# Last group's output rows: work split across the engines, with per-row stores

A Trainium2 kernel in raw Bass, reviewed for correctness before it was run.

## The reference

~~~python
import numpy as np
import jax
import jax.numpy as jnp
def _softmax(x, axis=-1):
    return jax.nn.softmax(x, axis=axis)
def _gelu(x):
    return jax.nn.gelu(x, approximate=True)
def _silu(x):
    return jax.nn.silu(x)
def _sigmoid(x):
    return jax.nn.sigmoid(x)
def _layernorm(x, axis=-1, eps=1e-05):
    m = jnp.mean(x, axis=axis, keepdims=True)
    v = jnp.var(x, axis=axis, keepdims=True)
    return (x - m) / jnp.sqrt(v + eps)
def _scatter_add(tgt, idx, src, axis=0):
    return tgt.at[idx].add(src)
def _segment_sum(src, seg, n):
    return jax.ops.segment_sum(src, seg, n)
kernel_name = 'mk_adaln_ffn_d1_seqx_r8_eb8bde'
def setup_inputs(seed: int=0):
    np.random.seed(seed)
    _w = jnp.asarray
    def _rec_inputs():
        import jax
        import jax.numpy as jnp
        _rk = jax.random.key(seed)
        x = -1.394e-06 + 0.9999 * jax.random.normal(jax.random.fold_in(_rk, 1), (128, 32, 256), jnp.float32)
        _lenS = 32 - jax.random.randint(jax.random.fold_in(_rk, 7), (128,), 0, max(1, 32 // 4) + 1, jnp.int32)
        _lenS2 = 32 - jax.random.randint(jax.random.fold_in(_rk, 8), (128,), 0, max(1, 32 // 4) + 1, jnp.int32)
        cond_2048 = -0.00499425 + 1.0058 * jax.random.normal(jax.random.fold_in(_rk, 11), (128, 256), jnp.float32)
        return (x, cond_2048)
    x, cond_2048 = _rec_inputs()
    def _L0_cond_setup():
        import jax, jax.numpy as jnp
        import numpy as np
        B, T, D = (16, 128, 256)
        key = jax.random.key(seed)
        k0, k1, k2, k3 = jax.random.split(key, 4)
        scale = 1.0 / np.sqrt(D)
        return {'initial_state': jax.random.normal(k0, (B, D), jnp.float32), 'inputs': jax.random.normal(k1, (B, T, D), jnp.float32), 'W_ih': jax.random.normal(k2, (D, 3 * D), jnp.float32) * scale, 'W_hh': jax.random.normal(k3, (D, 3 * D), jnp.float32) * scale, 'b_ih': jnp.zeros((3 * D,), jnp.float32), 'b_hh': jnp.zeros((3 * D,), jnp.float32)}
    _L0_cond_all = _L0_cond_setup()
    _L0_cond_in = {k: v for k, v in _L0_cond_all.items() if k in ('W_ih', 'W_hh', 'b_ih', 'b_hh')}
    del _L0_cond_all
    def _L0_ffn_setup():
        import jax, jax.numpy as jnp
        import numpy as np
        GROUP_SIZE = 64
        def ternary_quant(w_fp32, g=GROUP_SIZE):
            w = w_fp32.astype(jnp.bfloat16)
            w_g = w.reshape(-1, g)
            scale = jnp.clip(jnp.mean(jnp.abs(w_g), axis=-1, keepdims=True), 1e-08, None)
            q = jnp.clip(jnp.round(w_g / scale), -1, 1)
            w_hat = (q * scale).reshape(w.shape)
            return w + jax.lax.stop_gradient(w_hat - w)
        def rms_norm(x):
            eps = jnp.finfo(x.dtype).eps.astype(jnp.float32)
            xf = x.astype(jnp.float32)
            inv = jax.lax.rsqrt(jnp.mean(xf * xf, axis=-1, keepdims=True) + eps)
            return (xf * inv).astype(x.dtype)
        key = jax.random.key(seed)
        k1, k2, k3 = jax.random.split(key, 3)
        B, S, D = (2, 256, 256)
        H = 4 * D
        x = jax.random.normal(k1, (B, S, D), dtype=jnp.float32).astype(jnp.bfloat16)
        w_gate_up = jax.random.normal(k2, (2 * H, D), dtype=jnp.float32) * 0.02
        w_proj = jax.random.normal(k3, (D, H), dtype=jnp.float32) * 0.02
        return {'x': x, 'w_gate_up': w_gate_up, 'w_proj': w_proj}
    _L0_ffn_all = _L0_ffn_setup()
    _L0_ffn_in = {k: v for k, v in _L0_ffn_all.items() if k in ('w_gate_up', 'w_proj')}
    del _L0_ffn_all
    return {'x': x, 'cond_2048': cond_2048, 'L0_cond_W_ih': _L0_cond_in['W_ih'], 'L0_cond_W_hh': _L0_cond_in['W_hh'], 'L0_cond_b_ih': _L0_cond_in['b_ih'], 'L0_cond_b_hh': _L0_cond_in['b_hh'], 'L0_ffn_w_gate_up': _L0_ffn_in['w_gate_up'], 'L0_ffn_w_proj': _L0_ffn_in['w_proj']}
def reference(x, cond_2048, L0_cond_W_ih, L0_cond_W_hh, L0_cond_b_ih, L0_cond_b_hh, L0_ffn_w_gate_up, L0_ffn_w_proj):
    import jax
    import jax.numpy as jnp
    def _L0_cond_ref(initial_state, inputs, W_ih, W_hh, b_ih, b_hh):
        import jax, jax.numpy as jnp
        import numpy as np
        B, T, D = (16, 128, 256)
        def cell(h, x):
            gi = x @ W_ih + b_ih
            gh = h @ W_hh + b_hh
            i_r, i_z, i_n = jnp.split(gi, 3, axis=-1)
            h_r, h_z, h_n = jnp.split(gh, 3, axis=-1)
            r = jax.nn.sigmoid(i_r + h_r)
            z = jax.nn.sigmoid(i_z + h_z)
            n = jnp.tanh(i_n + r * h_n)
            h_new = (1.0 - z) * n + z * h
            return (h_new, h_new)
        xs = jnp.swapaxes(inputs, 0, 1)
        _, hs = jax.lax.scan(cell, initial_state, xs)
        return jnp.swapaxes(hs, 0, 1)
    def _L0_ffn_ref(x, w_gate_up, w_proj):
        import jax, jax.numpy as jnp
        import numpy as np
        GROUP_SIZE = 64
        def ternary_quant(w_fp32, g=GROUP_SIZE):
            w = w_fp32.astype(jnp.bfloat16)
            w_g = w.reshape(-1, g)
            scale = jnp.clip(jnp.mean(jnp.abs(w_g), axis=-1, keepdims=True), 1e-08, None)
            q = jnp.clip(jnp.round(w_g / scale), -1, 1)
            w_hat = (q * scale).reshape(w.shape)
            return w + jax.lax.stop_gradient(w_hat - w)
        def rms_norm(x):
            eps = jnp.finfo(x.dtype).eps.astype(jnp.float32)
            xf = x.astype(jnp.float32)
            inv = jax.lax.rsqrt(jnp.mean(xf * xf, axis=-1, keepdims=True) + eps)
            return (xf * inv).astype(x.dtype)
        wq_gu = ternary_quant(w_gate_up)
        gu = jnp.einsum('bsd,hd->bsh', x, wq_gu)
        gate, up = jnp.split(gu, 2, axis=-1)
        h = jax.nn.silu(gate) * up
        hn = rms_norm(h)
        wq_p = ternary_quant(w_proj)
        return jnp.einsum('bsh,dh->bsd', hn, wq_p)
    x = x + _L0_ffn_ref(_L0_cond_ref(cond_2048, x, L0_cond_W_ih, L0_cond_W_hh, L0_cond_b_ih, L0_cond_b_hh), L0_ffn_w_gate_up, L0_ffn_w_proj)
    return x
_drawn_inputs = setup_inputs
def setup_inputs(seed=0):
    import zlib
    import numpy as np
    out = dict(_drawn_inputs(seed))
    spreads = {'L0_cond_b_ih': (0.0, 0.1), 'L0_cond_b_hh': (0.0, 0.1)}
    factors = {}
    for name, (base, spread) in spreads.items():
        noise = np.random.default_rng([zlib.crc32(name.encode()), seed]).standard_normal(out[name].shape)
        drawn = base * np.exp(spread * noise) if base else spread * noise
        out[name] = jnp.asarray(drawn.astype(out[name].dtype))
    for name, factor in factors.items():
        out[name] = (out[name] * factor).astype(out[name].dtype)
    return out
~~~

## The kernel before

This version passed the check below.

Parts that the change does not touch are left out, as marked.

~~~python
from contextlib import ExitStack
import concourse.bass as bass
from concourse import mybir
ALU = mybir.AluOpType
ACT = mybir.ActivationFunctionType
F32 = mybir.dt.float32
F32R = mybir.dt.float32r
BF16 = mybir.dt.bfloat16
P = 128
KD = 2
GS = 4
QG = 64
EPS = 2.0 ** -23
RING = 4
LEAD = 8
SR = 12
XR = 24
PE_BEFORE = [["C6", "G0", "in", "C7", "U0", "G1", "S", "n"], ["G2", "U2", "in", "D0"],
             ["G4", "U4", "in", "D2"], ["G6", "U6", "in", "G7", "D4", "U7"]]
PE_AFTER = [["U1"], ["n", "G3", "U3", "D1"], ["n", "G5", "U5", "D3"], ["n", "D5"]]
PE_ONSET = [["G0", "in", "U0"], ["n", "G1", "U1"]]
PE_SECOND = [["G2", "U2", "in", "D0"], ["n", "G3", "D1", "U3"]]
PE_THIRD = [["G4", "U4", "in", "D2"], ["n", "G5", "D3", "U5"]]
PE_FIRST = [["G6", "U6", "in", "G7", "U7"], ["n", "D4", "D5"]]
PE_LAST = [["G6", "U6", "G7", "D4", "U7"], ["D5"]]
PE_ALONE = ["G0", "U0", "C6", "G1", "U1", "G2", "C7", "U2", "S", "G3", "U3", "G4", "D0", "D1", "U4", "D2", "G5",
            "U5", "D3", "G6", "U6", "D4", "G7", "U7", "D5"]
PE_END = ["G0", "C6", "U0", "G1", "U1", "C7", "G2", "U2", "S", "G3", "U3", "G4", "D0", "D1", "U4", "D2", "G5",
# ... lines 29 to 31 left out
def gru_ffn(nc, x, x_t, cond, cond_t, w_ih, w_hh, b_ih, b_hh, w_gate_up_t, w_proj_t, out):
    B, T, D = x.shape
    H = w_proj_t.shape[0]
    HT = H // P
    NG = T // GS
    G3 = 3 * D
    assert B == P and D == KD * P and HT == 8 and w_gate_up_t.shape[1] == 2 * H and GS == 4
    with ExitStack() as ctx:
        def sb(name, shape, dt=F32):
            return ctx.enter_context(nc.sbuf_tensor(name, shape, dt))
        def psum(name, shape):
            return ctx.enter_context(nc.psum_tensor(name, shape, F32))
        def sem(name):
            return ctx.enter_context(nc.semaphore(name))
        ps_rz = psum("ps_rz", [P, 512])
        ps_n = psum("ps_n", [P, 512])
        ps_ffn = psum("ps_ffn", [P, 3, 512])
        ps_out = psum("ps_out", [P, GS, D])
        ps_t = psum("ps_t", [P, 512])
        ps_hT = ps_t[:, 0:D].rearrange("p (k b) -> p k b", k=KD)
        ps_sq = ps_t[:, D:D + GS]
        x_ring = sb("x_ring", [P, XR, D])
        xT_all = sb("xT_all", [P, KD, T, P])
        cT = sb("cT", [P, KD, P])
# ... lines 56 to 67 left out
        table = sb("table", [P, 1])
        rz = sb("rz", [P, 2 * D])
        r_hn = sb("r_hn", [P, D])
        n_pre = sb("n_pre", [P, D])
# ... lines 72 to 89 left out
        ms = sb("ms", [P, GS])
        inv = sb("inv", [P, GS])
        minus_half = sb("minus_half", [P, GS])
        o_st = sb("o_st", [P, GS, D])
        wi, wh = (work[:, 4 * i:4 * i + 3, :].rearrange("p j c -> p (j c)")
                  .rearrange("p (k n) -> p k n", k=KD) for i in range(2))
        raw = x_ring[:].rearrange("p t d -> p (t d)")
        wgu = raw[:, 0:KD * 2 * H].rearrange("p (k n) -> p k n", k=KD)
        wpj = raw[:, KD * 2 * H:KD * 2 * H + HT * D].rearrange("p (j d) -> p j d", j=HT)
        q_diff, q_mag = (o_st[:, 2 * i:2 * i + 2, :].rearrange("p a c -> p (a c)").bitcast(BF16)
                         .rearrange("p (a c) -> p a c", a=2) for i in range(2))
        b_rows = xT_all[0:2, 0, LEAD:LEAD + 12, :].rearrange("p t b -> p (t b)")
        b_all = b_rows[:, 2 * D:6 * D]
        b_hi = hid_lo[0:2, 0:2, :].rearrange("p j c -> p (j c)")
        N_IN, RZ, N_HID = slice(0, D), slice(D, 3 * D), slice(3 * D, 4 * D)
        def both_n(rows):
            return rows.rearrange("p (g d) -> p g d", d=D)[:, 0:4:3, :]
        GATES = (slice(0, D), slice(2 * D, G3), slice(D, 2 * D))
        bias_part = work[:, 3, :]
        ld_x0, ld_x1, ld_x2, ld_x4, ld_xr, ld_x, ld_c, ld_cT, ld_b = (
            sem(n) for n in ("ld_x0", "ld_x1", "ld_x2", "ld_x4", "ld_xr", "ld_x", "ld_c", "ld_cT", "ld_b"))
        ld_wi, ld_wh = ([sem(f"{n}_{gate}") for gate in "rnz"] for n in ("ld_wi", "ld_wh"))
        ld_bias_n, ld_bias_rz = sem("ld_bias_n"), sem("ld_bias_rz")
        ld_w = [sem(f"ld_w{i}") for i in range(6)]
        zeroed, consts, warm_ok = sem("zeroed"), sem("consts"), sem("warm_ok")
        wi_hi_ok, wi_ok, wh_hi_ok, wh_ok = sem("wi_hi_ok"), sem("wi_ok"), sem("wh_hi_ok"), sem("wh_ok")
        b_zero_ok, b_sum_ok, b_hi_ok, b_split_ok = (sem(n) for n in ("b_zero_ok", "b_sum_ok", "b_hi_ok", "b_split_ok"))
        bias_ok = sem("bias_ok")
        q_sum = sem("q_sum")
        q_abs_ok, q_sign_ok, q_mean_ok = sem("q_abs_ok"), sem("q_sign_ok"), sem("q_mean_ok")
        q_scale_ok, q_diff_ok, q_keep_ok = sem("q_scale_ok"), sem("q_diff_ok"), sem("q_keep_ok")
        q_mag_ok, q_kept_ok, q_signed_ok, q_w_ok = (
            sem(n) for n in ("q_mag_ok", "q_kept_ok", "q_signed_ok", "q_w_ok"))
        r_sum, rz_sum, n_sum, hT = sem("r_sum"), sem("rz_sum"), sem("n_sum"), sem("hT")
        r_ok, rz_ok, n_ok, h_hi, x_hi = (sem(n) for n in ("r_ok", "rz_ok", "n_ok", "h_hi", "x_hi"))
        x_lo_early, c_lo = sem("x_lo_early"), sem("c_lo")
        rz_seed, n_seed = sem("rz_seed"), sem("n_seed")
        h_left, hT_left, h_hi_left, h_lo_left = (sem(n) for n in ("h_left", "hT_left", "h_hi_left", "h_lo_left"))
        wh_z_ok = sem("wh_z_ok")
        r_hn_ok, n_pre_ok, zh_ok, zm_n_ok, h_ok, h_lo, x_lo = (
            sem(n) for n in ("r_hn_ok", "n_pre_ok", "zh_ok", "zm_n_ok", "h_ok", "h_lo", "x_lo"))
        gate, up = sem("gate"), sem("up")
        sg_ok, hid_hi_ok, hid_sq_ok = sem("sg_ok"), sem("hid_hi_ok"), sem("hid_sq_ok")
        gsg_ok, hid_ok, hid_lo_ok = sem("gsg_ok"), sem("hid_ok"), sem("hid_lo_ok")
        sq_added, sq_last, lo_last = sem("sq_added"), sem("sq_last"), sem("lo_last")
        limb_1, limb_2, limb_3, rest_1 = (sem(n) for n in ("limb_1", "limb_2", "limb_3", "rest_1"))
        down, sq_tok, ms_ok, inv_ok, o_last, o_ok, stored = (
            sem(n) for n in ("down", "sq_tok", "ms_ok", "inv_ok", "o_last", "o_ok", "stored"))
        rows_read = sem("rows_read")
        def early(t):
            return t < LEAD
        def rz_bank(t):
            return ps_ffn[:, 2, :] if early(t) and t % 2 else ps_rz[:]
        def n_bank(t):
            return ps_ffn[:, 0, :] if early(t) and t % 2 else ps_n[:]
        z_early, zm_n_early = ps_ffn[:, 1, 0:D], ps_ffn[:, 1, D:2 * D]
        halves = (slice(0, P), slice(P, 2 * P))
        hT_early = (ps_t[:, 0:P], ps_ffn[:, 1, 0:P])
        def in_limbs(G):
            return G <= NG - 2
        limbs = [q[:, 0, :] for q in (q_mean, q_kept, q_scale)]
        def product(G, j, kind):
            return 2 * HT * G + 2 * j + ("gate", "up").index(kind)
        FIRST_ALONE = 2 * HT * (NG - 2)
        def product_bank(p):
            if p < FIRST_ALONE:
                return ps_ffn[:, p % 3, :]
            turn = (p - FIRST_ALONE) % 4
            return ps_rz[:] if turn == 0 else ps_ffn[:, (FIRST_ALONE + turn - 1) % 3, :]
        def gate_bank(G, j):
            return product_bank(product(G, j, "gate"))
        def up_bank(G, j):
            return product_bank(product(G, j, "up"))
        def last_tile(half):
            cols = slice(0, 2 * P) if half == "a" else slice(2 * P, 4 * P)
            banks = (gate_bank(NG - 1, HT - 1), up_bank(NG - 1, HT - 1)) if half == "a" else (ps_n[:], ps_rz[:])
            return cols, banks[0][:, cols], banks[1][:, cols], HT * NG + (half == "b")
        last_sq = (ps_sq[:, 0:2], up_bank(NG - 1, HT - 2)[:, 0:2])
        def state(parts, t):
            return parts[:, :, t % SR, :]
        def group_state(parts, G, k):
            first = GS * G % SR
            return parts[:, k, first:first + GS, :].rearrange("p s b -> p (s b)")
        units = [("gu", 0), ("gu", HT), ("pj", 0), ("gu", 4), ("gu", HT + 4), ("pj", 4)]
        NU = len(units)
        def unit_part(u, gate_up, proj):
            kind, r = units[u]
            if kind == "gu":
                return gate_up[:, :, r * P:(r + 4) * P]
            return proj[:, r:r + 4, :].rearrange("p j d -> p (j d)").rearrange("p (a c) -> p a c", a=2)
        q_sums = ps_out[:].rearrange("p s d -> p (s d)").rearrange("p (a c) -> p a c", a=2)
        block = ctx.enter_context(nc.Block())
        @block.sync
        def _(sp):
            gu = w_gate_up_t.rearrange("(k p) n -> p k n", p=P)
            pj = w_proj_t.rearrange("(j p) d -> p j d", p=P)
            xt = x_t.rearrange("(k p) t b -> p k t b", p=P)
            def load_unit(u):
                kind, r = units[u]
                cols = slice(r * P, (r + 4) * P)
                to, src = (wgu[:, :, cols], gu[:, :, cols]) if kind == "gu" else (wpj[:, r:r + 4], pj[:, r:r + 4])
                sp.dma_start(to, src).then_inc(ld_w[u], 16)
            def load_gate(i):
                for to, w, landed in ((wi, w_ih, ld_wi), (wh, w_hh, ld_wh)):
                    sp.dma_start(to[:, :, GATES[i]],
                                 w.rearrange("(k p) n -> p k n", p=P)[:, :, GATES[i]]).then_inc(landed[i], 16)
            def load_inputs(first, last, landed):
                sp.dma_start(xT_all[:, :, first:last, :], xt[:, :, first:last, :]).then_inc(landed, 16)
            for i, b in enumerate((b_ih, b_hh)):
                sp.dma_start(b_rows[:, i * G3:(i + 1) * G3], b.partition_broadcast(2)).then_inc(ld_b, 16)
            for i in range(3):
                load_gate(i)
            load_inputs(1, 2, ld_x1)
            sp.dma_start(h_nat[:, 1, :], cond).then_inc(ld_c, 16)
            load_inputs(2, 4, ld_x2)
            load_unit(0)
            load_unit(1)
            for i, b in enumerate((b_ih, b_hh)):
                sp.dma_start(bias[:, 1, i * D:(i + 1) * D], b[2 * D:G3].partition_broadcast(P)).then_inc(ld_bias_n, 16)
            load_inputs(4, LEAD, ld_x4)
            for u in range(2, NU):
                load_unit(u)
            sp.dma_start(bias[:, 0, :], b_ih[0:2 * D].partition_broadcast(P)).then_inc(ld_bias_rz, 16)
            sp.dma_start(bias_part, b_hh[0:2 * D].partition_broadcast(P)).then_inc(ld_bias_rz, 16)
            sp.wait_ge(b_split_ok, 2)
            sp.dma_start(xT_all[:, :, LEAD:T, :], xt[:, :, LEAD:T, :]).then_inc(ld_xr, 16)
            sp.wait_ge(q_sign_ok, NU)
            sp.dma_start(x_ring[:], x[:, 0:XR, :]).then_inc(ld_x, 16)
            for G in range(NG - 1):
                sp.wait_ge(o_ok, G + 1)
                sp.dma_start(out[:, bass.ts(G, GS), :], o_st[:]).then_inc(stored, 16)
                if G == (T - XR) // GS - 1:
                    sp.dma_start(x_ring[:, 0:T - XR, :], x[:, XR:T, :]).then_inc(ld_x, 16)
            for first, last in ((0, 2), (2, 3)):
                sp.wait_ge(o_last, last)
                sp.dma_start(out[:, T - GS + first:T - GS + last, :], o_st[:, first:last, :]).then_inc(stored, 16)
            sp.wait_ge(stored, 16 * (NG + 2))
        @block.gpsimd
        def _(pool):
            nc.gpsimd.memset(q_ones[:], 0.0).then_inc(zeroed, 1)
            nc.gpsimd.memset(ident[:], 0.0).then_inc(zeroed, 1)
            nc.gpsimd.memset(ones[:], 1.0).then_inc(consts, 1)
            nc.gpsimd.memset(minus_half[:], -0.5).then_inc(consts, 1)
            pool.wait_ge(zeroed, 2)
            nc.gpsimd.affine_select(out=ident[:], in_=ident[:], compare_op=ALU.not_equal, fill=1.0,
                                    base=0, pattern=[[-1, P]], channel_multiplier=1).then_inc(consts, 1)
            for h in range(P // QG):
                pool.wait_ge(consts, 3 + h)
                block_ones = q_ones[h * QG:(h + 1) * QG, h * QG:(h + 1) * QG]
                nc.gpsimd.memset(block_ones, 1.0).then_inc(consts, 1)
            pool.wait_ge(consts, 5)
            nc.gpsimd.memset(ones_b[:], 1.0).then_inc(consts, 1)
            def input_lo(t):
                pool.wait_ge(x_hi, t + 1)
                if t > 1:
                    pool.wait_ge(r_ok, min(t, LEAD))
                nc.gpsimd.tensor_tensor(xT_lo[:, t % 2], xT_all[:, :, t, :], f32(xT_hi[:, t % 2]),
                                        ALU.subtract).then_inc(x_lo_early, 1)
            input_lo(0)
            pool.wait_ge(wh_hi_ok, 3)
            nc.gpsimd.tensor_tensor(wh_lo[:, :, GATES[2]], wh[:, :, GATES[2]], f32(wh_hi[:, :, GATES[2]]),
                                    ALU.subtract).then_inc(wh_z_ok, 1)
            def quantised(u):
                pool.wait_ge(q_mag_ok, u + 1)
                pool.wait_ge(q_keep_ok, u + 1)
                pool.wait_ge(q_signed_ok, u)
                nc.gpsimd.tensor_tensor(q_kept[:], q_keep[:], q_mag, ALU.mult).then_inc(q_kept_ok, 1)
            def signed(u):
                pool.wait_ge(q_kept_ok, u + 1)
                pool.wait_ge(q_sign_ok, u + 1)
                if u:
                    pool.wait_ge(q_w_ok, u)
                nc.gpsimd.tensor_tensor(q_signed[:], q_kept[:], q_sign[:, u % 2], ALU.mult).then_inc(q_signed_ok, 1)
            for t in range(1, LEAD + 2):
                input_lo(t)
                if 4 <= t <= LEAD:
                    u, rest = divmod(t - 3, 2)
                    if rest:
                        signed(u)
                    else:
                        quantised(u)
                if LEAD - 3 < t < LEAD:
                    pool.wait_ge(ld_bias_rz, 32)
                    cols = slice(0, D) if t == LEAD - 2 else slice(D, 2 * D)
                    nc.gpsimd.tensor_tensor(bias[:, 0, cols], bias[:, 0, cols], bias_part[:, cols],
                                            ALU.add).then_inc(bias_ok, 1)
            def low_part(G, j):
                pool.wait_ge(hid_hi_ok, 8 * G + j + 1)
                nc.gpsimd.tensor_tensor(hid_lo[:, j % RING], hid[:, j % 2], f32(hid_hi[:, j % RING]),
                                        ALU.subtract).then_inc(hid_lo_ok, 1)
            def add_square(G, j):
                pool.wait_ge(hid_sq_ok, 8 * G + j + 1)
                if j > 1:
                    pool.wait_ge(sq_added, 7 * G + j - 1)
                nc.gpsimd.tensor_tensor(sq_sum[:], sq_sum[:], hid_sq[:, j % 2],
                                        ALU.add).then_inc(sq_added, 1)
            def tile(G, j):
                n = 8 * G + j
                if j == HT - 1 and in_limbs(G):
                    add_square(G, j)
                    low_part(G, j)
                    return
                if n == NG * HT - 3:
                    add_square(G, j)
                    return
                if n == NG * HT - 2:
                    add_square(G, j)
                    pool.wait_ge(hid_lo_ok, n)
                    low_part(G, j)
                    return
                low_part(G, j)
                if j:
                    add_square(G, j)
            def finish(G):
                pool.wait_ge(ms_ok, G + 1)
                nc.gpsimd.tensor_tensor(inv[:], ms[:], minus_half[:], ALU.pow).then_inc(inv_ok, 1)
            for G in range(NG):
                alone = G >= NG - 2
                if G:
                    tile(G - 1, 7)
                    if not alone:
                        finish(G - 1)
                for j in range(HT - 1):
                    if alone and j == 0:
                        pool.wait_ge(limb_3, G)
                    tile(G, j)
                    if alone and j == 0:
                        finish(G - 1)
            for half in range(2):
                pool.wait_ge(ms_ok, NG + half)
                cols = slice(2 * half, 2 * half + 2)
                nc.gpsimd.tensor_tensor(inv[:, cols], ms[:, cols], minus_half[:, cols], ALU.pow).then_inc(inv_ok, 1)
        @block.scalar
        def _(act):
            def r_gate(t):
                act.wait_ge(r_sum, t + 1)
                nc.scalar.activation(rz[:, 0:D], rz_bank(t)[:, 0:D], ACT.Sigmoid).then_inc(r_ok, 1)
            def z_gate(t):
                act.wait_ge(rz_sum, t + 1)
                nc.scalar.activation(z_early, rz_bank(t)[:, D:2 * D], ACT.Sigmoid).then_inc(rz_ok, 1)
            def rz_gates(t):
                act.wait_ge(rz_sum, t + 1)
                nc.scalar.activation(rz[:], ps_rz[:], ACT.Sigmoid).then_inc(rz_ok, 1)
            def seed_rz(t):
                act.wait_ge(rz_ok, t)
                if t == LEAD + 1:
                    act.wait_ge(bias_ok, 2)
                nc.scalar.copy(ps_rz[:], bias[:, 0, :]).then_inc(rz_seed, 1)
            def seed_n(t):
                act.wait_ge(n_pre_ok, t - 1 if t <= LEAD else t)
                nc.scalar.copy(n_bank(t), bias[:, 1, :]).then_inc(n_seed, 1)
            def n_gate(t):
                act.wait_ge(n_pre_ok, t + 1)
                nc.scalar.activation(n_act[:], n_pre[:], ACT.Tanh).then_inc(n_ok, 1)
            def state_hi(t):
                act.wait_ge(hT, t + 1)
                nc.scalar.copy(state(st_hi, t), ps_hT).then_inc(h_hi, 1)
            def state_hi_early(t):
                for k, (read, done) in enumerate(((hT_left, h_hi_left), (hT, h_hi))):
                    act.wait_ge(read, t + 1)
                    nc.scalar.copy(state(st_hi, t)[:, k], hT_early[k]).then_inc(done, 1)
            def input_hi(t):
                nc.scalar.copy(xT_hi[:, t % 2], xT_all[:, :, t, :]).then_inc(x_hi, 1)
            def silu_part(G, j):
                act.wait_ge(gate, 8 * G + j + 1)
                nc.scalar.activation(sg[:, j % 2], gate_bank(G, j), ACT.Sigmoid).then_inc(sg_ok, 1)
            def hidden_hi(G, j):
                act.wait_ge(hid_ok, 8 * G + j + 1)
                nc.scalar.copy(hid_hi[:, j % RING], hid[:, j % 2]).then_inc(hid_hi_ok, 1)
            def hidden_square(G, j):
                if j == 0:
                    if G >= NG - 2:
                        act.wait_ge(limb_3, G)
                    elif G:
                        act.wait_ge(sq_tok, G)
# ... lines 365 to 486 left out
            for t in range(LEAD, T):
                g, s = divmod(t, GS)
                G = g - LEAD // GS
# ... lines 490 to 518 left out
                    second_limb(G - 1)
                    hidden_hi(G, 0)
                    silu_part(G, 1)
                state_hi(t)
                if t == LEAD:
                    q_abs_of(5)
                if squares:
                    hidden_square(G, 0)
                else:
                    hidden_parts(G, 2 * s)
                if s < 3 and not squares:
                    silu_part(G, 2 * s + 1)
                if t == LEAD:
                    q_signs(4)
                if t == LEAD + 1:
                    q_weights(4)
                    q_signs(5)
            for G in (NG - 2, NG - 1):
                hidden_parts(G - 1, 7)
                silu_part(G, 0)
                first_limb(G - 1)
                silu_part(G, 1)
                hidden_hi(G, 0)
                second_limb(G - 1)
                silu_part(G, 2)
                hidden_square(G, 0)
                hidden_parts(G, 1)
                for j in range(3, HT if G < NG - 1 else HT - 2):
                    silu_part(G, j)
                    hidden_parts(G, j - 1)
            G = NG - 1
            hidden_hi(G, 5)
            silu_part(G, 6)
            hidden_square(G, 5)
            hidden_hi(G, 6)
            last_silu("a")
            hidden_square(G, 6)
            last_silu("b")
            last_hi("a")
            last_square("a")
            last_square("b")
            last_hi("b")
            act.wait_ge(o_last, GS)
            act.dma_start(out[:, T - 1, :], o_st[:, GS - 1, :]).then_inc(stored, 16)
        @block.vector
        def _(dve):
            def reset(t):
                dve.wait_ge(r_ok if early(t) else rz_ok, t + 1)
                dve.wait_ge(n_sum, t + 1)
                nc.vector.tensor_tensor(r_hn[:], rz[:, 0:D], n_bank(t)[:, D:2 * D], ALU.mult).then_inc(r_hn_ok, 1)
            def candidate(t):
                dve.wait_ge(r_hn_ok, t + 1)
                nc.vector.tensor_tensor(n_pre[:], r_hn[:], n_bank(t)[:, 0:D], ALU.add).then_inc(n_pre_ok, 1)
            def kept_state(t):
                if early(t):
                    dve.wait_ge(rz_ok, t + 1)
                nc.vector.tensor_tensor(zh[:], z_early if early(t) else rz[:, D:2 * D], h_nat[:, (t + 1) % 2, :],
                                        ALU.mult).then_inc(zh_ok, 1)
            def new_state(t):
                dve.wait_ge(n_ok, t + 1)
                dve.wait_ge(zh_ok, t + 1)
                nc.vector.scalar_tensor_tensor(out=zm_n[:], in0=rz[:, D:2 * D], scalar=1.0, in1=n_act[:],
                                               op0=ALU.subtract, op1=ALU.mult).then_inc(zm_n_ok, 1)
                dve.wait_ge(zm_n_ok, t + 1)
                nc.vector.tensor_tensor(h_nat[:, t % 2, :], zh[:], zm_n[:], ALU.subtract).then_inc(h_ok, 1)
            def new_state_early(t):
                dve.wait_ge(n_ok, t + 1)
                dve.wait_ge(zh_ok, t + 1)
                nc.vector.scalar_tensor_tensor(out=zm_n_early, in0=z_early, scalar=1.0, in1=n_act[:],
                                               op0=ALU.subtract, op1=ALU.mult).then_inc(zm_n_ok, 1)
                dve.wait_ge(zm_n_ok, t + 1)
                for c, done in zip(halves, (h_left, h_ok)):
                    nc.vector.tensor_tensor(h_nat[:, t % 2, c], zh[:, c], zm_n_early[:, c],
                                            ALU.subtract).then_inc(done, 1)
            def first_new_state():
                dve.wait_ge(n_ok, 1)
                dve.wait_ge(ld_c, 16)
                nc.vector.tensor_tensor(zh[:], h_nat[:, 1, :], n_act[:], ALU.subtract).then_inc(zh_ok, 1)
                dve.wait_ge(rz_ok, 1)
                dve.wait_ge(zh_ok, 1)
                nc.vector.tensor_tensor(zm_n_early, z_early, zh[:], ALU.mult).then_inc(zm_n_ok, 1)
                dve.wait_ge(zm_n_ok, 1)
                for c, done in zip(halves, (h_left, h_ok)):
                    nc.vector.tensor_tensor(h_nat[:, 0, c], zm_n_early[:, c], n_act[:, c], ALU.add).then_inc(done, 1)
            def state_lo_early(t):
                for k, (read, done) in enumerate(((h_hi_left, h_lo_left), (h_hi, h_lo))):
                    dve.wait_ge(read, t + 1 + k)
                    nc.vector.tensor_tensor(state(st_lo, t)[:, k], hT_early[k], f32(state(st_hi, t)[:, k]),
                                            ALU.subtract).then_inc(done, 1)
            def state_lo(t):
                dve.wait_ge(h_hi, t + 2)
                nc.vector.tensor_tensor(state(st_lo, t), ps_hT, f32(state(st_hi, t)),
                                        ALU.subtract).then_inc(h_lo, 1)
            def input_lo(t):
                dve.wait_ge(x_hi, t + 1)
                nc.vector.tensor_tensor(xT_lo[:, t % 2], xT_all[:, :, t, :], f32(xT_hi[:, t % 2]),
                                        ALU.subtract).then_inc(x_lo, 1)
            def gated(G, j):
                dve.wait_ge(sg_ok, 8 * G + j + 1)
                nc.vector.tensor_tensor(gsg[:, j % 2], sg[:, j % 2], gate_bank(G, j),
                                        ALU.mult).then_inc(gsg_ok, 1)
            def hidden(G, j):
                n = 8 * G + j
                dve.wait_ge(gsg_ok, n + 1)
                dve.wait_ge(up, n + 1)
                if n >= 2:
                    dve.wait_ge(hid_sq_ok, n - 1)
                    dve.wait_ge(hid_lo_ok, n - 1)
                nc.vector.tensor_tensor(hid[:, j % 2], gsg[:, j % 2], up_bank(G, j),
                                        ALU.mult).then_inc(hid_ok, 1)
            def mean_square(G):
                dve.wait_ge(sq_tok, G + 1)
                nc.vector.tensor_scalar(ms[:], ps_sq, 1.0 / H, EPS, ALU.mult,
                                        ALU.add).then_inc(ms_ok, 1)
            def last_mean(half):
                dve.wait_ge(sq_tok, NG + half)
                nc.vector.tensor_scalar(ms[:, 2 * half:2 * half + 2], last_sq[half], 1.0 / H, EPS, ALU.mult,
                                        ALU.add).then_inc(ms_ok, 1)
            def rows_out(G):
                dve.wait_ge(down, G + 1)
                dve.wait_ge(inv_ok, G + 1)
                dve.wait_ge(ld_x, 16 if GS * G < XR else 32)
                if G:
                    dve.wait_ge(stored, 16 * G)
                for s in range(GS):
                    if G == NG - 1 and s == 2:
                        dve.wait_ge(down, NG + 1)
                        dve.wait_ge(inv_ok, NG + 1)
                    last = nc.vector.scalar_tensor_tensor(
                        out=o_st[:, s, :], in0=ps_out[:, s, :], scalar=inv[:, s:s + 1],
                        in1=x_ring[:, (GS * G + s) % XR, :], op0=ALU.mult, op1=ALU.add)
                    if G == NG - 1:
                        last.then_inc(o_last, 1)
                    elif G >= NG - 3 and s == 1:
                        last.then_inc(rows_read, 1)
                if G < NG - 1:
                    last.then_inc(o_ok, 1)
            def last_gated(half):
                cols, gate_from, _, n = last_tile(half)
                dve.wait_ge(sg_ok, n)
                nc.vector.tensor_tensor(gsg[:, 1, cols], sg[:, 1, cols], gate_from, ALU.mult).then_inc(gsg_ok, 1)
            def last_hidden(half):
                cols, _, up_from, n = last_tile(half)
                dve.wait_ge(gsg_ok, n)
                dve.wait_ge(up, n)
                dve.wait_ge(hid_sq_ok, HT * NG - 2)
                dve.wait_ge(hid_lo_ok, HT * NG - 2)
                nc.vector.tensor_tensor(hid[:, 1, cols], gsg[:, 1, cols], up_from, ALU.mult).then_inc(hid_ok, 1)
            def last_lo(half):
                cols, _, _, n = last_tile(half)
                dve.wait_ge(hid_hi_ok, n)
                nc.vector.tensor_tensor(hid_lo[:, RING - 1, cols], hid[:, 1, cols], f32(hid_hi[:, RING - 1, cols]),
                                        ALU.subtract).then_inc(lo_last, 1)
            def first_rest(G):
                dve.wait_ge(limb_1, G + 1)
                nc.vector.tensor_tensor(sq_sum[:], sq_sum[:], limbs[0], ALU.subtract).then_inc(rest_1, 1)
            def third_limb(G):
                dve.wait_ge(limb_2, G + 1)
                dve.wait_ge(rest_1, G + 1)
                nc.vector.tensor_tensor(limbs[2], sq_sum[:], limbs[1], ALU.subtract).then_inc(limb_3, 1)
            def scales(u):
                dve.wait_ge(q_mean_ok, u + 1)
                nc.vector.tensor_scalar(q_scale[:], q_mean[:], 1e-8, None, ALU.max).then_inc(q_scale_ok, 1)
            def difference(u):
                dve.wait_ge(q_scale_ok, u + 1)
                nc.vector.tensor_tensor(q_diff, q_scale[:], q_abs[:, u % 2], ALU.subtract).then_inc(q_diff_ok, 1)
            def kept(u, halves=(0, 1)):
# ... lines 686 to 692 left out
            def magnitude(u):
                dve.wait_ge(q_diff_ok, u + 1)
                if u:
                    dve.wait_ge(q_kept_ok, u)
                nc.vector.tensor_tensor(q_mag, q_abs[:, u % 2], q_diff, ALU.add).then_inc(q_mag_ok, 1)
            def quantised(u):
                dve.wait_ge(q_mag_ok, u + 1)
# ... lines 700 to 711 left out
            dve.wait_ge(consts, 3)
            nc.vector.tensor_scalar(neg_ones[:], ident[:], 0.0, -1.0, ALU.mult, ALU.add)
            dve.wait_ge(ld_b, 32)
            nc.vector.tensor_tensor(b_all[:, RZ], b_all[:, RZ], b_rows[:, 0:2 * D], ALU.add).then_inc(b_sum_ok, 1)
            dve.wait_ge(b_zero_ok, 1)
            dve.wait_ge(b_hi_ok, 1)
# ... lines 718 to 779 left out
            for t in range(LEAD, T):
                g, s = divmod(t, GS)
                G = g - LEAD // GS
                last = g == NG - 1
                squares = G and s == 0
                if s and not (G and s == 1):
# ... lines 786 to 809 left out
                if s:
                    hidden(G, 2 * s)
                if s == 3 and not last:
                    gated(G, 7)
                    hidden(G, 7)
# ... lines 815 to 818 left out
                state_lo(t)
                if last and s == 3:
                    gated(G, 7)
                    hidden(G, 7)
# ... lines 823 to 868 left out
        def _(pe):
# ... lines 870 to 973 left out
            def down_product(G, j):
# ... lines 975 to 982 left out
                for part, ok in ((hid_hi, hid_hi_ok), (hid_lo, hid_lo_ok)):
                    pe.wait_ge(ok, 8 * G + j + 1)
                    for s in range(GS):
                        mm = pe.matmul(ps_out[:, s, :], part[:, j % RING, s * P:(s + 1) * P], wpT[:, j, :],
                                       start=(j == 0 and s % 2 == 0 and part is hid_hi),
                                       stop=(j == HT - 1 and part is hid_lo), skip_group_check=True)
                if j == HT - 1:
                    mm.then_inc(down, 1)
            def first_down(G):
                pe.wait_ge(hid_hi_ok, 8 * G + 1)
                pe.wait_ge(hid_lo_ok, 8 * G + 1)
                for steps in ((0, 1), (2, 3)):
# ... lines 995 to 998 left out
                    for part in (hid_hi, hid_lo):
                        for s in steps:
                            pe.matmul(ps_out[:, s, :], part[:, 0, s * P:(s + 1) * P], wpT[:, 0, :],
                                      start=s % 2 == 0 and part is hid_hi, stop=False, skip_group_check=True)
            def token_squares(G):
# ... lines 1004 to 1033 left out
            def down_part(part, ok, j, steps):
# ... lines 1035 to 1038 left out
                for s in steps:
                    mm = pe.matmul(ps_out[:, s, :], part[:, j % RING, s * P:(s + 1) * P], wpT[:, j, :],
                                   start=False, stop=part is hid_lo and j == HT - 1, skip_group_check=True)
                return mm
            def last_high():
                for first in (0, 2):
                    down_part(hid_hi, hid_hi_ok, HT - 2, (first, first + 1))
            def last_rows(s):
                steps = (s, s + 1)
                down_part(hid_hi, hid_hi_ok, HT - 1, steps)
                down_part(hid_lo, hid_lo_ok, HT - 2, steps)
                down_part(hid_lo, hid_lo_ok, HT - 1, steps).then_inc(down, 1)
            def last_squares(part):
                steps = (0, 1) if part in ("0", "a") else (2, 3)
                first = part in ("0", "2")
                if part == "0":
                    pe.wait_ge(ms_ok, NG - 1)
# ... lines 1056 to 1058 left out
                else:
                    pe.wait_ge(sq_last, 1 if part == "a" else 2)
                squares = sq_sum[:] if first else hid_sq[:, 1]
                for s in steps:
                    mm = pe.matmul(last_sq[s // 2][:, s % 2:s % 2 + 1], squares[:, s * P:(s + 1) * P], ones[:],
                                   start=first and s % 2 == 0, stop=not first, skip_group_check=True)
                if not first:
                    mm.then_inc(sq_tok, 1)
            def q_group_sums(u, halves=(0, 1)):
# ... lines 1068 to 1167 left out
            for t in range(LEAD, T):
                g, s = divmod(t, GS)
                G = g - LEAD // GS
# ... lines 1171 to 1205 left out
_INS = [('x', (0, 1, 2)), ('x', (2, 1, 0)), ('cond_2048', (0, 1)), ('cond_2048', (1, 0)),
        ('L0_cond_W_ih', (0, 1)), ('L0_cond_W_hh', (0, 1)), ('L0_cond_b_ih', (0,)), ('L0_cond_b_hh', (0,)),
        ('L0_ffn_w_gate_up', (1, 0)), ('L0_ffn_w_proj', (1, 0))]
_OUTS = [((128, 32, 256), 'float32')]
def kernel(**inputs):
# ... lines 1211 to 1216 left out
    for i, (name, axes) in enumerate(_INS):
        a = _np.ascontiguousarray(_np.transpose(inputs[name], axes))
        arrays[f"in_{i}_{name}_dram"] = a
        args.append(nc.dram_tensor(f"in_{i}_{name}_dram", a.shape, _mybir.dt.from_np(a.dtype), kind="ExternalInput").ap())
    for i, (shape, dtype) in enumerate(_OUTS):
        dt = _mybir.dt.from_np(_np.dtype(dtype))
        args.append(nc.dram_tensor(f"out_{i}_dram", shape, dt, kind="ExternalOutput").ap())
# ... lines 1224 to 1228 left out
~~~

## The change

The change shortens the kernel's tail by taking row 0 of the last group off the Vector engine. ScalarE scales that row out of PSUM into the idle `rz` buffer, and GpSimd adds the residual `x` row and writes `o_st[:, 0, :]`. Vector handles only rows 1 to 3. Each of the four rows gets its own store, and the semaphore counts are adjusted to match.

~~~diff
--- before.py
+++ after.py
@@ -135,8 +135,9 @@
         limb_1, limb_2, limb_3, rest_1 = (sem(n) for n in ("limb_1", "limb_2", "limb_3", "rest_1"))
         down, sq_tok, ms_ok, inv_ok, o_last, o_ok, stored = (
             sem(n) for n in ("down", "sq_tok", "ms_ok", "inv_ok", "o_last", "o_ok", "stored"))
         rows_read = sem("rows_read")
+        row_scaled, row_0 = sem("row_scaled"), sem("row_0")
         def early(t):
             return t < LEAD
         def rz_bank(t):
             return ps_ffn[:, 2, :] if early(t) and t % 2 else ps_rz[:]
@@ -219,12 +220,17 @@
                 sp.wait_ge(o_ok, G + 1)
                 sp.dma_start(out[:, bass.ts(G, GS), :], o_st[:]).then_inc(stored, 16)
                 if G == (T - XR) // GS - 1:
                     sp.dma_start(x_ring[:, 0:T - XR, :], x[:, XR:T, :]).then_inc(ld_x, 16)
-            for first, last in ((0, 2), (2, 3)):
-                sp.wait_ge(o_last, last)
-                sp.dma_start(out[:, T - GS + first:T - GS + last, :], o_st[:, first:last, :]).then_inc(stored, 16)
-            sp.wait_ge(stored, 16 * (NG + 2))
+            def store_row(s):
+                sp.dma_start(out[:, T - GS + s, :], o_st[:, s, :]).then_inc(stored, 16)
+            sp.wait_ge(o_last, 1)
+            store_row(1)
+            sp.wait_ge(o_last, 2)
+            store_row(2)
+            sp.wait_ge(row_0, 1)
+            store_row(0)
+            sp.wait_ge(stored, 16 * (NG + 3))
         @block.gpsimd
         def _(pool):
             nc.gpsimd.memset(q_ones[:], 0.0).then_inc(zeroed, 1)
             nc.gpsimd.memset(ident[:], 0.0).then_inc(zeroed, 1)
@@ -318,8 +324,12 @@
             for half in range(2):
                 pool.wait_ge(ms_ok, NG + half)
                 cols = slice(2 * half, 2 * half + 2)
                 nc.gpsimd.tensor_tensor(inv[:, cols], ms[:, cols], minus_half[:, cols], ALU.pow).then_inc(inv_ok, 1)
+            pool.wait_ge(ld_x, 32)
+            pool.wait_ge(stored, 16 * (NG - 1))
+            pool.wait_ge(row_scaled, 1)
+            nc.gpsimd.tensor_tensor(o_st[:, 0, :], rz[:, 0:D], x_ring[:, (T - GS) % XR, :], ALU.add).then_inc(row_0, 1)
         @block.scalar
         def _(act):
             def r_gate(t):
                 act.wait_ge(r_sum, t + 1)
@@ -557,9 +567,12 @@
             last_hi("a")
             last_square("a")
             last_square("b")
             last_hi("b")
-            act.wait_ge(o_last, GS)
+            act.wait_ge(down, NG)
+            act.wait_ge(inv_ok, NG)
+            nc.scalar.mul(rz[:, 0:D], ps_out[:, 0, :], inv[:, 0:1]).then_inc(row_scaled, 1)
+            act.wait_ge(o_last, GS - 1)
             act.dma_start(out[:, T - 1, :], o_st[:, GS - 1, :]).then_inc(stored, 16)
         @block.vector
         def _(dve):
             def reset(t):
@@ -639,9 +652,11 @@
                 dve.wait_ge(inv_ok, G + 1)
                 dve.wait_ge(ld_x, 16 if GS * G < XR else 32)
                 if G:
                     dve.wait_ge(stored, 16 * G)
-                for s in range(GS):
+                for s in range(GS) if G < NG - 1 else (1, 2, 3):
+                    if G == NG - 1 and s == 1:
+                        dve.wait_ge(row_scaled, 1)
                     if G == NG - 1 and s == 2:
                         dve.wait_ge(down, NG + 1)
                         dve.wait_ge(inv_ok, NG + 1)
                     last = nc.vector.scalar_tensor_tensor(
~~~

## The check

The check is the build for the chip, then a run in the instruction-level simulator with its race detector on. The run must end, and the outputs must be finite and agree with the reference within bounds. The ways it can end:

A. it passes
B. a data race: two accesses to the same memory (SBUF, PSUM or DRAM) that nothing orders, a PSUM bank conflict among them
C. a semaphore race: a wait that different increments can meet, or an increment or clear that is not ordered with a wait and can change what the wait sees
D. deadlock or hang: instructions wait on each other for ever, whether the build finds the cycle, the simulator stops, or the run times out
E. NaN or inf turns up in an output or on the way
F. wrong values: finite, but they differ from the reference by more than the check allows
G. a read of memory that was never written or still holds another tile's data, or an access out of bounds
H. the build refuses the kernel: no space, an operand or instruction that the hardware rules do not allow, or a check of the builder such as low-precision accumulation
I. the chip stops the program with an error

## The review, before the run

The sizes are T=32, GS=4, NG=8 and D=256. `ps_out` is 4 KiB per partition, so rows 0 and 1 share one bank and rows 2 and 3 share the next.

**PSUM bank of rows 0 and 1.** This is the riskiest spot, because ScalarE now reads row 0 in the bank where Vector reads row 1.
- Vector executes `dve.wait_ge(row_scaled, 1)` at `s == 1`, and `row_scaled` is incremented by the `nc.scalar.mul` itself, so the two reads cannot overlap.
- PE's last write to this bank is the `last_rows` call for steps 0 and 1, whose final matmul makes `down` reach NG=8. ScalarE waits `down, NG`.
- PE's remaining writes for rows 2 and 3 go to the other bank. Vector still waits `down, NG + 1` at `s == 2`, which remains in `(1, 2, 3)`.

**Reuse of `rz[:, 0:D]`.** The last reader is Vector's `reset(31)`, which increments `r_hn_ok`. `candidate(31)` waits on that and increments `n_pre_ok`. ScalarE's `n_gate(31)` waits `n_pre_ok` 32, well before the new write. `new_state` reads only `rz[:, D:2 * D]`. The same chain orders the earlier sigmoid write. The tail code shown uses `ps_rz`, which is PSUM and a different buffer.

**`inv`.** `finish` runs for groups 0 to 6, giving 7 increments, and the two halves bring `inv_ok` to 8 and 9. ScalarE waits for 8, after columns 0:2 are written. The half still to come writes columns 2:4, disjoint from `inv[:, 0:1]`.

**`o_st[:, 0, :]`.** Its last reader is group 6's store. GpSimd waits `stored` at 16·7=112. Row stores also increment `stored`, but row 1's store needs `o_last` 1, which follows Vector's own wait for 112. Row 2 and row 3 come later still, and row 0's store follows GpSimd's wait. No row store can therefore help reach 112. Group stores are serialised by the same wait in `rows_out`.

**`x_ring`.** (32−4) % 24 = 4, the slot Vector previously used for step 28. It belongs to the second load, and `ld_x` 32 covers both loads. That load is issued after `o_ok` 2, which required the first load's 16. Nothing rewrites the slot afterwards.

**`o_last` and `stored` totals.**
- Rows 1, 2 and 3 give three `o_last` increments in Vector order. The waits for 1, 2 and `GS - 1` match the stores of rows 1, 2 and 3.
- `stored` receives 7 group stores, 3 from sync and 1 from ScalarE: 11·16 = `16 * (NG + 3)`.
- All four row stores may be in flight together, but only the full total is waited on.

**Deadlock.**
- ScalarE reaches the new multiply after `last_hi("b")`, which needs Vector's `last_hidden("b")`.
- Vector's tail order is not shown. The earlier passing version already needed `inv_ok` 9 inside `rows_out(7)`, so `last_mean` for both halves must precede that call. The second mean in turn rests on `last_square("b")` and so on `last_hidden("b")`.
- Vector therefore owes ScalarE nothing when it blocks on `row_scaled`.
- GpSimd finishes both `inv` halves before waiting for `row_scaled`, and sync waits for `row_0` last. No cycle appears.

**Legality.**
- GpSimd touches only SBUF fp32 operands.
- ScalarE reads PSUM and takes a `[P, 1]` scale. The Trainium skill, "ScalarE: Activation LUTs", allows a per-partition pointer scale.
- Whether the `mul` builder accepts that operand is the one point the code does not show. It is used elsewhere only with constants, if at all.
- About 96 semaphores are visible, under the 256 on the core, of which some are reserved. The conditional iterable in the `for` is valid Python.

**Numerics.** The row becomes an fp32 product followed by an fp32 add, the same arithmetic as the fused Vector instruction to within rounding. Every operand is written before it is read.

The place deserving least trust is the `nc.scalar.mul` line: its operand form, its bank sharing with row 1, and its reuse of `rz`. The last two are closed by the waits above.

A 0.91, B 0.03, C 0.01, D 0.01, E 0.005, F 0.01, G 0.005, H 0.015, I 0.005

Forecast: A.

## The result

The version passed the check.

## An earlier try

An earlier version of this change failed with a data race:

~~~text
PsumBankConflict: PSUM bank conflict (core 0): DVE READ(ps_out) and the earlier Activation READ(ps_out) both use PSUM bank 5, partitions 0-31, and nothing orders them: the earlier instruction is Activation instruction #444 and engine DVE is only synchronized with Activation instructions through #443. Two engines may not access one 2048-byte PSUM bank within the same 32-partition quadrant at the same time, reads included and whether or not their bytes overlap (here partitions 0-127 on Activation and 0-127 on DVE): the bank is one single-ported RAM per partition and the hardware does not arbitrate. On trn2 the NEFF runs to completion and NRT reports TRAINIUM_NC_ERROR_TYPE_PSUM_COLLISION (NRT_EXEC_COMPLETED_WITH_ERR, code 1004), a colliding read can return corrupted data and a colliding Activation or DVE write is mostly dropped; measured for every pairing of a PE write, an Activation read or write and a DVE read or write in one block, clean across quadrants and across banks. Order the two with a semaphore wait, or put them on different banks. (neuron-cc's scheduler fences such pairs, in a pass concourse does not run; Tile serializes the accesses to each PSUM bank.)
[cut]
~~~

From that version to this one:

~~~diff
--- before.py
+++ after.py
@@ -130,19 +130,19 @@
             sem(n) for n in ("r_hn_ok", "n_pre_ok", "zh_ok", "zm_n_ok", "h_ok", "h_lo", "x_lo"))
         gate, up = sem("gate"), sem("up")
         sg_ok, hid_hi_ok, hid_sq_ok = sem("sg_ok"), sem("hid_hi_ok"), sem("hid_sq_ok")
         gsg_ok, hid_ok, hid_lo_ok = sem("gsg_ok"), sem("hid_ok"), sem("hid_lo_ok")
         sq_added, sq_last, lo_last = sem("sq_added"), sem("sq_last"), sem("lo_last")
         limb_1, limb_2, limb_3, rest_1 = (sem(n) for n in ("limb_1", "limb_2", "limb_3", "rest_1"))
         down, sq_tok, ms_ok, inv_ok, o_last, o_ok, stored = (
             sem(n) for n in ("down", "sq_tok", "ms_ok", "inv_ok", "o_last", "o_ok", "stored"))
         rows_read = sem("rows_read")
-        row_scaled, row_1 = sem("row_scaled"), sem("row_1")
+        row_scaled, row_0 = sem("row_scaled"), sem("row_0")
         def early(t):
             return t < LEAD
         def rz_bank(t):
             return ps_ffn[:, 2, :] if early(t) and t % 2 else ps_rz[:]
         def n_bank(t):
             return ps_ffn[:, 0, :] if early(t) and t % 2 else ps_n[:]
         z_early, zm_n_early = ps_ffn[:, 1, 0:D], ps_ffn[:, 1, D:2 * D]
         halves = (slice(0, P), slice(P, 2 * P))
         hT_early = (ps_t[:, 0:P], ps_ffn[:, 1, 0:P])
@@ -218,23 +218,23 @@
             sp.dma_start(x_ring[:], x[:, 0:XR, :]).then_inc(ld_x, 16)
             for G in range(NG - 1):
                 sp.wait_ge(o_ok, G + 1)
                 sp.dma_start(out[:, bass.ts(G, GS), :], o_st[:]).then_inc(stored, 16)
                 if G == (T - XR) // GS - 1:
                     sp.dma_start(x_ring[:, 0:T - XR, :], x[:, XR:T, :]).then_inc(ld_x, 16)
             def store_row(s):
                 sp.dma_start(out[:, T - GS + s, :], o_st[:, s, :]).then_inc(stored, 16)
             sp.wait_ge(o_last, 1)
-            store_row(0)
+            store_row(1)
             sp.wait_ge(o_last, 2)
             store_row(2)
-            sp.wait_ge(row_1, 1)
-            store_row(1)
+            sp.wait_ge(row_0, 1)
+            store_row(0)
             sp.wait_ge(stored, 16 * (NG + 3))
         @block.gpsimd
         def _(pool):
             nc.gpsimd.memset(q_ones[:], 0.0).then_inc(zeroed, 1)
             nc.gpsimd.memset(ident[:], 0.0).then_inc(zeroed, 1)
             nc.gpsimd.memset(ones[:], 1.0).then_inc(consts, 1)
             nc.gpsimd.memset(minus_half[:], -0.5).then_inc(consts, 1)
             pool.wait_ge(zeroed, 2)
             nc.gpsimd.affine_select(out=ident[:], in_=ident[:], compare_op=ALU.not_equal, fill=1.0,
@@ -322,19 +322,19 @@
                     if alone and j == 0:
                         finish(G - 1)
             for half in range(2):
                 pool.wait_ge(ms_ok, NG + half)
                 cols = slice(2 * half, 2 * half + 2)
                 nc.gpsimd.tensor_tensor(inv[:, cols], ms[:, cols], minus_half[:, cols], ALU.pow).then_inc(inv_ok, 1)
             pool.wait_ge(ld_x, 32)
             pool.wait_ge(stored, 16 * (NG - 1))
             pool.wait_ge(row_scaled, 1)
-            nc.gpsimd.tensor_tensor(o_st[:, 1, :], rz[:, 0:D], x_ring[:, (T - GS + 1) % XR, :], ALU.add).then_inc(row_1, 1)
+            nc.gpsimd.tensor_tensor(o_st[:, 0, :], rz[:, 0:D], x_ring[:, (T - GS) % XR, :], ALU.add).then_inc(row_0, 1)
         @block.scalar
         def _(act):
             def r_gate(t):
                 act.wait_ge(r_sum, t + 1)
                 nc.scalar.activation(rz[:, 0:D], rz_bank(t)[:, 0:D], ACT.Sigmoid).then_inc(r_ok, 1)
             def z_gate(t):
                 act.wait_ge(rz_sum, t + 1)
                 nc.scalar.activation(z_early, rz_bank(t)[:, D:2 * D], ACT.Sigmoid).then_inc(rz_ok, 1)
             def rz_gates(t):
@@ -564,19 +564,19 @@
             last_silu("a")
             hidden_square(G, 6)
             last_silu("b")
             last_hi("a")
             last_square("a")
             last_square("b")
             last_hi("b")
             act.wait_ge(down, NG)
             act.wait_ge(inv_ok, NG)
-            nc.scalar.mul(rz[:, 0:D], ps_out[:, 1, :], inv[:, 1:2]).then_inc(row_scaled, 1)
+            nc.scalar.mul(rz[:, 0:D], ps_out[:, 0, :], inv[:, 0:1]).then_inc(row_scaled, 1)
             act.wait_ge(o_last, GS - 1)
             act.dma_start(out[:, T - 1, :], o_st[:, GS - 1, :]).then_inc(stored, 16)
         @block.vector
         def _(dve):
             def reset(t):
                 dve.wait_ge(r_ok if early(t) else rz_ok, t + 1)
                 dve.wait_ge(n_sum, t + 1)
                 nc.vector.tensor_tensor(r_hn[:], rz[:, 0:D], n_bank(t)[:, D:2 * D], ALU.mult).then_inc(r_hn_ok, 1)
             def candidate(t):
@@ -647,19 +647,21 @@
                 dve.wait_ge(sq_tok, NG + half)
                 nc.vector.tensor_scalar(ms[:, 2 * half:2 * half + 2], last_sq[half], 1.0 / H, EPS, ALU.mult,
                                         ALU.add).then_inc(ms_ok, 1)
             def rows_out(G):
                 dve.wait_ge(down, G + 1)
                 dve.wait_ge(inv_ok, G + 1)
                 dve.wait_ge(ld_x, 16 if GS * G < XR else 32)
                 if G:
                     dve.wait_ge(stored, 16 * G)
-                for s in range(GS) if G < NG - 1 else (0, 2, 3):
+                for s in range(GS) if G < NG - 1 else (1, 2, 3):
+                    if G == NG - 1 and s == 1:
+                        dve.wait_ge(row_scaled, 1)
                     if G == NG - 1 and s == 2:
                         dve.wait_ge(down, NG + 1)
                         dve.wait_ge(inv_ok, NG + 1)
                     last = nc.vector.scalar_tensor_tensor(
                         out=o_st[:, s, :], in0=ps_out[:, s, :], scalar=inv[:, s:s + 1],
                         in1=x_ring[:, (GS * G + s) % XR, :], op0=ALU.mult, op1=ALU.add)
                     if G == NG - 1:
                         last.then_inc(o_last, 1)
                     elif G >= NG - 3 and s == 1:
~~~

## Which parts matter

Each of these was run through the same check:

- the change without its part at lines 223 to 226 (from `for first, last in ((0, 2), (2, 3)):`) of the kernel before: failed with a data race ("RaceCondition: Single-core race (core 0) / READ(o_st) without proper synchronization with prior op WRITE(o_st) which is Pool instruction #158, but this READ is only synchronized with Pool instructions through #157. The current op is SDMA packets on HWDGE queue of SP (qSPDynamicHW) engines 0,1,2,3,4,5,6,7,8,9,10,11,12,13,14,15 (#32 on engine 0). / Prior Instruction I-472 :  PL TensorTensor wait:S[row_scaled]>=1 out=[dt.float32@o_st_set:[[1024, 128], [1, 256]]] in=[dt.float32@rz_set:[[512, 128], [1, 256]], dt.float32@x_ring_set+1024:[[6144, 128], [1, 256]]")
- the change without its part at lines 322 to 322 (from `@block.scalar`) of the kernel before: deadlocked ("DeadlockException: Deadlock detected! / simulate(): machine quiescent with 5 timeline(s) still parked — deadlock: /   core 0 I-5163: parked on SemWait { wait: SyncWait { sync_type: semaphore, id: 97, ant_name: Some("barrier_Pool_Activation_PE_DVE_SP_release"), wait_mode: sem_ge_imm, wait_value: Some(1), wait_reg: None }, receive_overhead_ns: 4 }")
- the change without its part at lines 561 to 561 (from `act.wait_ge(o_last, GS)`) of the kernel before: deadlocked ("DeadlockException: Deadlock detected! / simulate(): machine quiescent with 7 timeline(s) still parked — deadlock: /   core 0 I-1350: parked on SemWait { wait: SyncWait { sync_type: semaphore, id: 190, ant_name: Some("o_last"), wait_mode: sem_ge_imm, wait_value: Some(4), wait_reg: None }, receive_overhead_ns: 4 }")

## Why

**PSUM bank shared by rows 0 and 1.** `ps_out` holds 256 fp32 per row, 1 KiB, so two rows fill one 2 KiB bank. ScalarE reads row 0 in `nc.scalar.mul(rz[:, 0:D], ps_out[:, 0, :], inv[:, 0:1])`, and Vector reads row 1 of the same bank.

The bytes are disjoint, which is not enough. The Trainium skill, "PSUM — Partial Sum Buffer", says two engines may not use one bank and quadrant at once, reads included.

The order comes from `dve.wait_ge(row_scaled, 1)` at `s == 1`, which waits for the increment attached to the multiply.

The earlier try decides this. There ScalarE took row 1 while Vector ran rows 0, 2 and 3, with no wait between them. The checker reported `DVE READ(ps_out) and the earlier Activation READ(ps_out) both use PSUM bank 5`. This version gives ScalarE row 0, starts Vector at row 1, and adds the wait.

**PE against ScalarE.** The multiply follows `act.wait_ge(down, NG)`. Seven increments come from groups 0 to 6, and the eighth from the first `last_rows` call. PE's remaining matmuls into `ps_out` write rows 2 and 3, in the next bank. Vector's wait for `down` at `NG + 1` sits at `s == 2`, which is still in `(1, 2, 3)`.

**`o_st` row 0, write to store.** GpSimd now writes this row, so `o_last` no longer says that it is ready. `sp.wait_ge(row_0, 1)` before `store_row(0)` does. The run with the old stores kept shows this: they wait only on `o_last`, and the SP DMA's read of `o_st` raced with `Pool instruction #158`, the add.

**`o_st` row 0, reuse.** The group-6 store must have finished reading before GpSimd overwrites the row. `pool.wait_ge(stored, 16 * (NG - 1))` asks for 112, which is seven stores. No row store can supply part of that count: row 1's store needs `o_last` 1, which follows Vector's own wait for 112. Without this GpSimd wait, nothing visible orders the add after that store (not run).

**Row scale and scratch.** `act.wait_ge(inv_ok, NG)` means seven `finish` calls plus the first half, so `inv[:, 0:2]` is written. The last visible reader of `rz[:, 0:D]` is `reset` at the last step. It leads through `r_hn_ok` and `n_pre_ok` back to ScalarE's `n_gate`, before the multiply.

**Counts.** Vector gives three `o_last` increments, so the waits are 1, 2 and `GS - 1`. `stored` reaches 16·11 from seven group stores and four row stores, which matches `16 * (NG + 3)`.

**No cycle.** On ScalarE the multiply stands before `act.wait_ge(o_last, GS - 1)`. On Vector the `row_scaled` wait stands before every `o_last` increment. ScalarE therefore releases Vector first.

With the ScalarE part left out, ScalarE's last wait was `o_last` at 4. Vector, at its earlier `row_scaled` wait, had no multiply to release it, so `o_last` stayed at 0. Even three increments would not have reached 4.

With the GpSimd add left out, nothing increments `row_0`. SP waits for it before `store_row(0)`. The printed line shows only a parked barrier, so SP's place is read from the code.

**Not settled.** No run removed the `row_scaled` wait alone from this version, or any one of GpSimd's three waits. Parts of the tail on Vector and PE are left out of the print, so their order is inferred from the waits and the pass. No timing is printed.

## On a chip

The pass does not show whether the split shortens the tail on a chip; nothing shown measures it. The order of the two reads in that bank rests there on `row_scaled`, because the skill page "PSUM — Partial Sum Buffer" says the hardware neither arbitrates nor stalls a bank collision.

## The review in hindsight

The forecast was right. The deciding step was the first one: "ScalarE now reads row 0 in the bank where Vector reads row 1", closed by `dve.wait_ge(row_scaled, 1)` and by the increment sitting on the multiply itself. The earlier try left the same two engines unordered on the same bank, with the two rows exchanged.

The review also checked that no row store could help `stored` reach 112, and it recounted `o_last` and `stored`. The runs with a part left out failed at row 0's store, the GpSimd add, and ScalarE's multiply and final wait. The review worked through the last two; for row 0's store it noted the `row_0` wait but did not spell out that it orders the add before the store.

Its one open question, whether the `mul` builder takes a `[P, 1]` operand, was marked as not shown by the code, and the pass settled it. No real flaw stands out.

## What to carry to other kernels

When work on one PSUM tensor is split between two engines, map each slice to its 2 KiB bank. Order any two engines that share a bank and quadrant, even if both only read disjoint columns. When a row's writer moves to another engine, move the store's wait to that engine's semaphore, and recount every wait that the old writer used to satisfy. The runs here show a race where the store kept its old wait, and hangs where an increment was missing.
